# A change to a kernel

A Trainium2 kernel in raw Bass. Each change is traced through the code before it is run; then its result is given, and at the end why.

## The inputs

The reference program's inputs, by name, type and shape:

~~~text
x: float32 [50000, 160]
src: int32 [50000]
dst: int32 [50000]
edge_attr_32: float32 [50000, 32]
node_vec1: float32 [50000, 1]
L0_gnn_W1: float32 [64, 8, 64]
L0_gnn_W2: float32 [32, 8, 64]
L0_gnn_W3: float32 [64, 8, 32]
L0_gnn_W4: float32 [32, 8, 32]
L0_gnn_Wm: float32 [160, 160]
L0_gnn_bm: float32 [160]
L0_gnn_Wu: float32 [320, 160]
L0_gnn_bu: float32 [160]
~~~

## The kernel

This version passes the check below.

~~~python
from contextlib import ExitStack
import concourse.bass as bass
from concourse import mybir
F32 = mybir.dt.float32
BF16 = mybir.dt.bfloat16
I32 = mybir.dt.int32
U32 = mybir.dt.uint32
ALU = mybir.AluOpType
ACT = mybir.ActivationFunctionType
P = 128
TILES = 4
GE = P * TILES
D = 160
NS, NV, DE = 64, 32, 32
NQ = 12
NPROD = 22
USES = 7
EPS = 1e-5
def shift(group, by, m=2):
    j, u = group
    return j + (u + by) // m, (u + by) % m
def number(group, m=2):
    return group[0] * m + group[1]
def at_least(group, least, m=2):
    return not isinstance(group[0], int) or number(group, m) >= least
def run_slots(engine, slot, first, last, loop_from, loop_to, m=2):
    assert loop_from % m == 0 and loop_to % m == 0
    for s in range(first, loop_from):
        slot((s // m, s % m))
    with engine.Fori(loop_from // m, loop_to // m) as j:
        for u in range(m):
            slot((j, u))
    for s in range(loop_to, last):
        slot((s // m, s % m))
def build(nc, x, dst_idx, src_idx, src_row, edge_attr, w1, w2, w3, w4, wm_t, wu, bu, ident, select,
          sum_select, lower, trash, out):
    n_nodes = x.shape[0]
    n_groups = dst_idx.shape[0]
    n_rows = (n_nodes + 2 * P - 1) // P * P
    full = n_nodes // GE
    rest = (n_nodes - full * GE) // TILES
    n_out = full + (rest > 0)
    assert rest * TILES + full * GE == n_nodes
    agg = nc.dram_tensor("agg", [n_rows, D], F32, kind="Internal").ap()
    with ExitStack() as ctx:
        def sb(name, shape, dt=F32):
            return ctx.enter_context(nc.sbuf_tensor(name, shape, dt))
        def two(name, shape, dt=F32):
            return [sb(f"{name}{u}", shape, dt) for u in range(2)]
        def sem(name):
            return ctx.enter_context(nc.semaphore(name))
        ident_sb = sb("ident_sb", [P, P])
        ident_bf = sb("ident_bf", [P, P], BF16)
        select_sb = sb("select_sb", [3 * DE, NQ * P], BF16)
        sum_sb = sb("sum_sb", [P, NV])
        lower_sb = sb("lower_sb", [P, P])
        trash_sb = sb("trash_sb", [P, TILES])
        ones_bf = sb("ones_bf", [P, 1], BF16)
        w1_sb = sb("w1_sb", [P, 4, NS])
        w2_sb = sb("w2_sb", [P, 2, NS])
        w3_sb = sb("w3_sb", [P, P])
        w4_sb = sb("w4_sb", [P, 2, NV])
        wc_s = sb("wc_s", [P, D])
        wc_v = sb("wc_v", [97, D])
        wux_a = sb("wux_a", [P, D])
        wux_b = sb("wux_b", [33, D])
        zeros = sb("zeros", [P, 14 * D])
        dst_sb = two("dst_sb", [P, TILES], I32)
        src_sb = two("src_sb", [P, TILES], I32)
        row_sb = two("row_sb", [P, TILES, P], I32)
        e_sb = two("e_sb", [P, TILES, DE])
        e_low = sb("e_low", [P, TILES, DE])
        e3 = two("e3", [P, TILES, 3, DE], BF16)
        xg = two("xg", [P, TILES, D])
        spread = sb("spread", [P, TILES, 4, P])
        eT = two("eT", [3 * DE, GE], BF16)
        XY = two("XY", [P, 6, GE])
        prod = two("prod", [P, NPROD, GE])
        S_sb = two("S_sb", [P, GE])
        V_sb = two("V_sb", [97, GE])
        same = two("same", [P, TILES, P])
        same_low = two("same_low", [P, TILES, P], BF16)
        msg = two("msg", [P, TILES, D])
        summed = two("summed", [P, 2, 2 * D + 2])
        to_trash = sb("to_trash", [P, TILES])
        moved = sb("moved", [P, TILES])
        row_idx = two("row_idx", [P, TILES], I32)
        stage = prod[0][:, :, :].rearrange("p n e -> p (n e)")
        wm_a, wm_b = stage[:, 0:225], stage[0:32, 225:450]
        wu2_a, wu2_b = stage[:, 450:610], stage[0:32, 610:770]
        select_st = stage[0:3 * DE, 1024:1024 + NQ * P]
        nodes = prod[0][:, :, :].rearrange("p n e -> p (n e)")
        nodes2 = prod[1][:, :, :].rearrange("p n e -> p (n e)")
        xn = [nodes[:, b * 640:(b + 1) * 640] for b in range(4)]
        an = [nodes[:, (4 + b) * 640:(5 + b) * 640] for b in range(4)]
        yn = [nodes[:, (8 + b) * 640:(9 + b) * 640] for b in range(4)]
        on = [nodes2[:, b * 640:(b + 1) * 640] for b in range(4)]
        xTa = [nodes2[:, 2560 + b * GE:2560 + (b + 1) * GE] for b in range(2)]
        xTb = [nodes2[0:33, 3584 + b * GE:3584 + (b + 1) * GE] for b in range(2)]
        stats = two("stats", [P, TILES, 6])
        mv = two("mv", [P, TILES, 2])
        eps_sb = sb("eps_sb", [P, 1])
        std = two("std", [P, TILES])
        rstd = two("rstd", [P, TILES])
        shift_n = two("shift_n", [P, TILES])
        ps = ctx.enter_context(nc.psum_tensor("ps", [P, 8, 512], F32))
        M_BANK, S_BANK, V_BANK, T_BANK, E_BANK = 0, 2, 3, 4, 6
        msg_ps = ps[:, M_BANK:M_BANK + 2, 0:2 * D]
        sum_ps = ps[:, M_BANK:M_BANK + 2, 0:2 * D + 2]
        consts_in = sem("consts_in")
        table_zero = sem("table_zero")
        dst_e_in = [sem(f"dst_e_in{u}") for u in range(2)]
        src_in = [sem(f"src_in{u}") for u in range(2)]
        x_gathered = [sem(f"x_gathered{u}") for u in range(2)]
        scattered = sem("scattered")
        nodes_in = [sem(f"nodes_in{b}") for b in range(4)]
        nodes_out = [sem(f"nodes_out{b}") for b in range(4)]
        e_rests = sem("e_rests")
        parts_added_pool = sem("parts_added_pool")
        same_low_done = sem("same_low_done")
        pool_passed = sem("pool_passed")
        wc_ready = sem("wc_ready")
        t_ready = sem("t_ready")
        e_ready = sem("e_ready")
        S_ready = sem("S_ready")
        V_ready = sem("V_ready")
        msg_ready = sem("msg_ready")
        summed_ready = sem("summed_ready")
        xT_ready = sem("xT_ready")
        upd_ready = sem("upd_ready")
        x_spread = sem("x_spread")
        e_rounded = sem("e_rounded")
        scaled = sem("scaled")
        t_free = sem("t_free")
        S_copied = sem("S_copied")
        V_copied = sem("V_copied")
        msg_copied = sem("msg_copied")
        summed_copied = sem("summed_copied")
        xT_copied = sem("xT_copied")
        std_done = sem("std_done")
        normed = sem("normed")
        setup_done = sem("setup_done")
        wc_copied = sem("wc_copied")
        multiplied = sem("multiplied")
        parts_added_dve = sem("parts_added_dve")
        same_done = sem("same_done")
        idx_step = sem("idx_step")
        ones_set = sem("ones_set")
        ln_step = sem("ln_step")
        dve_passed = sem("dve_passed")
        rstd_step = sem("rstd_step")
        LN = 9
        ZEROINGS = n_rows // P // 14
        DVE_SETUP = 10
        def hold(engine, passed):
            engine.sem_inc(passed, 1)
        block = ctx.enter_context(nc.Block())
        @block.sync
        def _(sp):
            for to, frm in (
                (select_st, select), (wm_a, wm_t[0:P, :]), (wm_b, wm_t[P:D, :]),
                (wu2_a, wu[D:D + P, :]), (wu2_b, wu[D + P:2 * D, :]),
                (ident_sb[:, :], ident), (sum_sb[:, :], sum_select), (lower_sb[:, :], lower),
                (trash_sb[:, :], trash), (wux_a[:, :], wu[0:P, :]), (wux_b[0:32, :], wu[P:D, :]),
                (wux_b[32:33, :], bu), (w3_sb[:, :], w3), (w4_sb[:, :, :], w4),
            ):
                sp.dma_start(to, frm).then_inc(consts_in, 16)
            sp.dma_start(w1_sb[:, :, :], w1).then_inc(consts_in, 16)
            sp.dma_start(w2_sb[:, :, :], w2).then_inc(consts_in, 16)
            def load_dst_e(g):
                if at_least(g, 2):
                    sp.wait_ge(x_gathered[g[1]], g[0] * 64)
                    sp.wait_ge(e_rests, number(g) * 2 - 2)
                sp.dma_start(dst_sb[g[1]][:, :], dst_idx[number(g), :, :]).then_inc(dst_e_in[g[1]], 16)
                sp.dma_start(e_sb[g[1]][:, :, :], edge_attr[number(g), :, :, :]).then_inc(dst_e_in[g[1]], 16)
            def load_src(g):
                if at_least(g, 2):
                    sp.wait_ge(idx_step, number(g) * 3 - 3)
                sp.dma_start(src_sb[g[1]][:, :], src_idx[number(g), :, :]).then_inc(src_in[g[1]], 16)
                sp.dma_start(row_sb[g[1]][:, :, :],
                             src_row[number(g), :, :].to_broadcast([P, GE])
                             .rearrange("p (s e) -> p s e", s=TILES)).then_inc(src_in[g[1]], 16)
            def slot(s):
                if not isinstance(s[0], int) or 0 <= number(s) + 3 < n_groups:
                    load_dst_e(shift(s, 3))
                if not isinstance(s[0], int) or 0 <= number(s) < n_groups:
                    load_src(s)
            run_slots(sp, slot, -3, n_groups, 2, (n_groups - 3) // 2 * 2)
            sp.wait_ge(scattered, 16 * TILES * n_groups)
            def load_nodes(c, parts):
                if at_least(c, 4, 4):
                    sp.wait_ge(ln_step, number(c, 4) * LN - 4 * LN + 1)
                b = c[1]
                rows = number(c, 4) * GE
                for to, frm in ((xn[b], x), (an[b], agg)):
                    sp.dma_start(to[0:parts, :],
                                 frm[bass.ds(rows, parts * TILES), :].rearrange("(p s) d -> p (s d)", s=TILES)
                                 ).then_inc(nodes_in[b], 16)
            def node_slot(c):
                parts = rest if isinstance(c[0], int) and number(c, 4) == full else P
                load_nodes(c, parts)
            run_slots(sp, node_slot, 0, n_out, 4, full // 4 * 4, 4)
        @block.gpsimd
        def _(pool):
            def gather(g, q):
                if q == 0:
                    pool.wait_ge(dst_e_in[g[1]], g[0] * 32 + 32)
                    if at_least(g, 2):
                        pool.wait_ge(x_spread, number(g) * 4 - 4)
                hold(pool, pool_passed)
                nc.gpsimd.indirect_dma_start(
                    xg[g[1]][:, q, :], None, x,
                    bass.IndirectOffsetOnAxis(dst_sb[g[1]][:, q:q + 1].bitcast(U32), 0)
                ).then_inc(x_gathered[g[1]], 16)
            def e_rest(g, step):
                pool.wait_ge(e_rounded, number(g) * 2 + step + 1)
                high, mid, low = (e3[g[1]][:, :, k, :] for k in range(3))
                if step == 0:
                    if at_least(g, 1):
                        pool.wait_ge(e_rests, number(g) * 2)
                    nc.gpsimd.tensor_tensor(e_low[:, :, :], e_sb[g[1]][:, :, :], high, ALU.subtract).then_inc(e_rests, 1)
                else:
                    pool.wait_ge(e_rests, number(g) * 2 + 1)
                    nc.gpsimd.tensor_tensor(low, e_low[:, :, :], mid, ALU.subtract).then_inc(e_rests, 1)
            def add_parts(g, step):
                if step == 0:
                    pool.wait_ge(multiplied, number(g) * NQ + NQ + 2)
                else:
                    pool.wait_ge(parts_added_pool, number(g) * 2 + 1)
                total = prod[g[1]][:, 16, :]
                nc.gpsimd.tensor_tensor(total, total, prod[g[1]][:, 18 + 2 * step, :],
                                        ALU.add).then_inc(parts_added_pool, 1)
            def mask_same(g):
                pool.wait_ge(same_done, number(g) + 1)
                if at_least(g, 2):
                    pool.wait_ge(summed_ready, number(g) - 1)
                nc.gpsimd.tensor_tensor(same_low[g[1]][:, :, :], same[g[1]][:, :, :],
                                        lower_sb[:, :].unsqueeze(1).to_broadcast([P, TILES, P]),
                                        ALU.mult).then_inc(same_low_done, 1)
            def scatter(g, q):
                if q == 0:
                    pool.wait_ge(summed_copied, number(g) + 1)
                    pool.wait_ge(idx_step, number(g) * 3 + 3)
                if at_least(g, 1) or q:
                    pool.wait_ge(scattered, number(g) * 64 + q * 16)
                else:
                    pool.wait_ge(table_zero, 16 * ZEROINGS)
                hold(pool, pool_passed)
                nc.gpsimd.indirect_dma_start(
                    agg, bass.IndirectOffsetOnAxis(row_idx[g[1]][:, q:q + 1].bitcast(U32), 0),
                    summed[g[1]][:, q // 2, q % 2 * D:(q % 2 + 1) * D], None, compute_op=ALU.add).then_inc(scattered, 16)
            pool.wait_ge(consts_in, 16 * 16)
            def slot(s):
                live = lambda d: not isinstance(s[0], int) or 0 <= number(s) + d < n_groups
                for q in range(TILES):
                    if live(-3):
                        scatter(shift(s, -3), q)
                    if live(2):
                        gather(shift(s, 2), q)
                    if q < 2 and live(-1):
                        add_parts(shift(s, -1), q)
                    if q == 2 and live(-1):
                        mask_same(shift(s, -1))
                    if q % 2 == 1 and live(2):
                        e_rest(shift(s, 2), q // 2)
            run_slots(pool, slot, -2, n_groups + 3, 4, (n_groups - 2) // 2 * 2)
            def node_slot(c):
                n = number(c, 4)
                parts = rest if isinstance(n, int) and n == full else P
                pool.wait_ge(normed, n + 1)
                hold(pool, pool_passed)
                pool.dma_start(out[bass.ds(n * GE, parts * TILES), :].rearrange("(p s) d -> p (s d)", s=TILES),
                               on[c[1]][0:parts, :]).then_inc(nodes_out[c[1]], 16)
            run_slots(pool, node_slot, 0, n_out, 4, full // 4 * 4, 4)
            for b in range(4):
                pool.wait_ge(nodes_out[b], 16 * ((n_out - b + 3) // 4))
        @block.scalar
        def _(act):
            act.wait_ge(consts_in, 16 * 16)
            half = 0.5 ** 0.5
            nc.scalar.mul(w1_sb[:, :, :], w1_sb[:, :, :], half / (64 * 8) ** 0.5).then_inc(scaled, 1)
            nc.scalar.mul(w2_sb[:, :, :], w2_sb[:, :, :], half / (3 * 32 * 8) ** 0.5).then_inc(scaled, 1)
            nc.scalar.mul(w3_sb[:, :], w3_sb[:, :], half / (64 * 8) ** 0.5).then_inc(scaled, 1)
            nc.scalar.mul(w4_sb[:, :, :], w4_sb[:, :, :], half / (32 * 8) ** 0.5).then_inc(scaled, 1)
            act.sem_inc(t_free, 2)
            def spread_x(g, k):
                if k == 0:
                    act.wait_ge(x_gathered[g[1]], g[0] * 64 + 64)
                    if at_least(g, 1):
                        act.wait_ge(t_ready, number(g) * USES - USES + 5)
                    frm = xg[g[1]][:, :, 0:NS].unsqueeze(2).to_broadcast([P, TILES, 2, NS])
                    to = spread[:, :, 0, :].rearrange("p q (r a) -> p q r a", r=2)
                else:
                    frm = xg[g[1]][:, :, NS + k - 1:D:3].unsqueeze(2).to_broadcast([P, TILES, 4, NV])
                    to = spread[:, :, k, :].rearrange("p q (r a) -> p q r a", r=4)
                nc.scalar.activation(to, frm, ACT.Copy).then_inc(x_spread, 1)
            def evacuate(g, k):
                if k == 0 and at_least(g, 2):
                    act.wait_ge(multiplied, number(g) * NQ - NQ + 2)
                act.wait_ge(t_ready, number(g) * USES + k + 1)
                bank = ps[:, T_BANK + (g[1] * USES + k) % 2, :]
                if k == 0:
                    to, frm = eT[g[1]][:, :], bank.bitcast(BF16)[0:3 * DE, 0:GE]
                else:
                    to, frm = XY[g[1]][:, k - 1, :], bank
                nc.scalar.activation(to, frm, ACT.Copy).then_inc(t_free, 1)
            def round_e(g, step):
                if step == 0:
                    act.wait_ge(dst_e_in[g[1]], g[0] * 32 + 32)
                    if at_least(g, 2):
                        act.wait_ge(t_ready, number(g) * USES - 2 * USES + 1)
                else:
                    act.wait_ge(e_rests, number(g) * 2 + 1)
                nc.scalar.activation(e3[g[1]][:, :, step, :], (e_low if step else e_sb[g[1]])[:, :, :],
                                     ACT.Copy).then_inc(e_rounded, 1)
            def zero_table(first, last):
                for k in range(first, last):
                    act.dma_start(agg.rearrange("(p k r) d -> p k (r d)", p=P, r=14)[:, k, :],
                                  zeros[:, :]).then_inc(table_zero, 16)
            def copy_S(g):
                act.wait_ge(S_ready, number(g) + 1)
                if at_least(g, 2):
                    act.wait_ge(msg_ready, number(g) - 1)
                nc.scalar.activation(S_sb[g[1]][:, :], ps[:, S_BANK, :], ACT.Copy).then_inc(S_copied, 1)
            def copy_V(g):
                act.wait_ge(V_ready, number(g) + 1)
                if at_least(g, 2):
                    act.wait_ge(msg_ready, number(g) - 1)
                nc.scalar.activation(V_sb[g[1]][0:96, :], ps[0:96, V_BANK, :], ACT.Copy).then_inc(V_copied, 1)
            def copy_msg(g):
                act.wait_ge(msg_ready, number(g) + 1)
                if at_least(g, 2):
                    act.wait_ge(summed_ready, number(g) - 1)
                nc.scalar.activation(msg[g[1]][:, :, :].rearrange("p (a b) d -> p a (b d)", a=2), msg_ps,
                                     ACT.Copy).then_inc(msg_copied, 1)
            def copy_summed(g):
                act.wait_ge(summed_ready, number(g) + 1)
                if at_least(g, 2):
                    act.wait_ge(scattered, number(g) * 64 - 64)
                nc.scalar.activation(summed[g[1]][:, :, :], sum_ps, ACT.Copy).then_inc(summed_copied, 1)
            def slot(s):
                live = lambda d: not isinstance(s[0], int) or 0 <= number(s) + d < n_groups
                if isinstance(s[0], int) and -1 <= number(s) < 3:
                    zero_table(ZEROINGS * (number(s) + 1) // 4, ZEROINGS * (number(s) + 2) // 4)
                if live(0):
                    evacuate(s, 5)
                    evacuate(s, 6)
                if live(2):
                    round_e(shift(s, 2), 0)
                if live(-2):
                    copy_msg(shift(s, -2))
                if live(1):
                    for k in range(4):
                        spread_x(shift(s, 1), k)
                if live(-2):
                    copy_summed(shift(s, -2))
                if live(2):
                    round_e(shift(s, 2), 1)
                if live(-1):
                    copy_V(shift(s, -1))
                    copy_S(shift(s, -1))
                if live(1):
                    for k in range(5):
                        evacuate(shift(s, 1), k)
            act.wait_ge(setup_done, 1)
            run_slots(act, slot, -2, n_groups + 2, 4, (n_groups - 2) // 2 * 2)
            def node_slot(c):
                n, b = number(c, 4), c[1]
                parts = rest if isinstance(n, int) and n == full else P
                if not isinstance(n, int) or n < n_out:
                    act.wait_ge(xT_ready, n + 1)
                    if at_least(c, 2, 4):
                        act.wait_ge(upd_ready, n - 1)
                    nc.scalar.activation(xTa[b % 2].rearrange("k (s p) -> k s p", s=TILES)[:, :, 0:parts],
                                         ps[:, 4 + b % 2, :].rearrange("k (s p) -> k s p", s=TILES)[:, :, 0:parts],
                                         ACT.Copy).then_inc(xT_copied, 1)
                    nc.scalar.activation(xTb[b % 2][0:32].rearrange("k (s p) -> k s p", s=TILES)[:, :, 0:parts],
                                         ps[0:32, 6 + b % 2, :].rearrange("k (s p) -> k s p", s=TILES)[:, :, 0:parts],
                                         ACT.Copy).then_inc(xT_copied, 1)
                if at_least(c, 2, 4):
                    d = shift(c, -2, 4)
                    m, b = number(d, 4), d[1]
                    parts = rest if isinstance(m, int) and m == full else P
                    act.wait_ge(rstd_step, m * 2 + 2)
                    if at_least(d, 4, 4):
                        act.wait_ge(nodes_out[b], d[0] * 16)
                    for q in range(TILES):
                        last = nc.scalar.activation(on[b][0:parts, q * D:(q + 1) * D], yn[b][0:parts, q * D:(q + 1) * D],
                                                    ACT.Identity, bias=shift_n[b % 2][0:parts, q:q + 1],
                                                    scale=rstd[b % 2][0:parts, q:q + 1])
                    last.then_inc(normed, 1)
                if at_least(c, 1, 4) and not (isinstance(n, int) and n > n_out):
                    d = shift(c, -1, 4)
                    m, v = number(d, 4), d[1] % 2
                    parts = rest if isinstance(m, int) and m == full else P
                    act.wait_ge(ln_step, m * LN + LN)
                    if at_least(d, 2, 4):
                        act.wait_ge(rstd_step, m * 2 - 2)
                    nc.scalar.activation(std[v][0:parts], mv[v][0:parts, :, 1], ACT.Sqrt,
                                         bias=eps_sb[0:parts, :]).then_inc(std_done, 1)
            run_slots(act, node_slot, 0, n_out + 2, 8, full // 4 * 4, 4)
        @block.vector
        def _(dve):
            nc.vector.memset(zeros[:, :], 0.0).then_inc(setup_done, 1)
            nc.vector.memset(ones_bf[:, :], 1.0).then_inc(setup_done, 1)
            nc.vector.memset(eps_sb[:, :], EPS).then_inc(setup_done, 1)
            for u in range(2):
                nc.vector.memset(V_sb[u][96:97, :], 1.0).then_inc(setup_done, 1)
            dve.wait_ge(consts_in, 16 * 16)
            nc.vector.tensor_copy(ident_bf[:, :], ident_sb[:, :]).then_inc(setup_done, 1)
            nc.vector.tensor_copy(select_sb[:, :], select_st).then_inc(setup_done, 1)
            nc.vector.scalar_tensor_tensor(wux_a[:, 0:P], ident_sb[:, :], 2.0, wux_a[:, 0:P],
                                           ALU.mult, ALU.add).then_inc(setup_done, 1)
            nc.vector.scalar_tensor_tensor(wux_b[0:32, P:D], ident_sb[0:32, 0:32], 2.0, wux_b[0:32, P:D],
                                           ALU.mult, ALU.add).then_inc(setup_done, 1)
            dve.wait_ge(wc_ready, 1)
            nc.vector.tensor_copy(wc_s[:, :], ps[:, M_BANK, 0:D]).then_inc(wc_copied, 1)
            nc.vector.tensor_copy(wc_v[:, :], ps[0:97, M_BANK + 1, 0:D]).then_inc(wc_copied, 1)
            dve.wait_ge(setup_done, DVE_SETUP - 1)
            nc.vector.memset(to_trash[:, :], 0.0).then_inc(setup_done, 1)
            dve.sem_inc(multiplied, 2)
            def multiply(g, q):
                if q == 0:
                    if at_least(g, 2):
                        dve.wait_ge(S_ready, number(g) - 1)
                        dve.wait_ge(V_ready, number(g) - 1)
                    dve.wait_ge(t_free, number(g) * USES + 4)
                if q == 4:
                    dve.wait_ge(t_free, number(g) * USES + 7)
                if q == 6:
                    dve.wait_ge(t_free, number(g) * USES + 9)
                dve.wait_ge(e_ready, number(g) * NQ + q + 1)
                tiles = XY[g[1]]
                if q < 4:
                    count, first, frm = 1, q, tiles[:, 0:1, :]
                elif q < 6:
                    count, first, frm = 3, 4 + 3 * (q - 4), tiles[:, 1:4, :]
                else:
                    fours, i = divmod(q - 6, 3)
                    step = 4 + fours - (1 + i)
                    count, first, frm = 2, 10 + 2 * (q - 6), tiles[:, 1 + i:4 + fours + 1:step, :]
                edge = ps[:, E_BANK + q % 2, :].unsqueeze(1).to_broadcast([P, count, GE])
                nc.vector.tensor_tensor(prod[g[1]][:, first:first + count, :], frm, edge,
                                        ALU.mult).then_inc(multiplied, 1)
            def add_parts(g, step):
                if step == 0:
                    dve.wait_ge(multiplied, number(g) * NQ + 9 + 2)
                else:
                    dve.wait_ge(parts_added_dve, number(g) * 2 + 1)
                total = prod[g[1]][:, 10, :]
                nc.vector.tensor_tensor(total, total, prod[g[1]][:, 12 + 2 * step, :],
                                        ALU.add).then_inc(parts_added_dve, 1)
            def find_same(g):
                dve.wait_ge(src_in[g[1]], g[0] * 32 + 32)
                if at_least(g, 2):
                    dve.wait_ge(summed_ready, number(g) - 1)
                nc.vector.tensor_tensor(same[g[1]][:, :, :], row_sb[g[1]][:, :, :],
                                        src_sb[g[1]][:, :].unsqueeze(2).to_broadcast([P, TILES, P]),
                                        ALU.is_equal).then_inc(same_done, 1)
            def rows(g, step):
                n = number(g)
                if step == 1:
                    dve.wait_ge(idx_step, n * 3 + 1)
                    dve.wait_ge(summed_copied, n + 1)
                    nc.vector.scalar_tensor_tensor(moved[:, :].rearrange("p (a b) -> p a b", a=2),
                                                   summed[g[1]][:, :, 2 * D:2 * D + 2], 1.0,
                                                   to_trash[:, :].rearrange("p (a b) -> p a b", a=2),
                                                   ALU.min, ALU.mult).then_inc(idx_step, 1)
                    return
                if step == 2:
                    dve.wait_ge(idx_step, n * 3 + 2)
                    if at_least(g, 2):
                        dve.wait_ge(scattered, n * 64 - 64)
                    nc.vector.tensor_tensor(row_idx[g[1]][:, :], moved[:, :], src_sb[g[1]][:, :],
                                            ALU.add).then_inc(idx_step, 1)
                    return
                if at_least(g, 1):
                    dve.wait_ge(idx_step, n * 3)
                dve.wait_ge(src_in[g[1]], g[0] * 32 + 32)
                nc.vector.tensor_tensor(to_trash[:, :], trash_sb[:, :], src_sb[g[1]][:, :],
                                        ALU.subtract).then_inc(idx_step, 1)
            dve.wait_ge(setup_done, DVE_SETUP)
            def slot(s):
                live = lambda d: not isinstance(s[0], int) or 0 <= number(s) + d < n_groups
                for q in range(NQ):
                    if live(0):
                        multiply(s, q)
                    if q < 2 and live(-1):
                        add_parts(shift(s, -1), q)
                    if q == 0 and live(-1):
                        find_same(shift(s, -1))
                    if 6 <= q <= 8 and live(-2):
                        rows(shift(s, -2), q - 6)
            run_slots(dve, slot, 0, n_groups + 2, 4, n_groups // 2 * 2)
            dve.wait_ge(scattered, 16 * TILES * n_groups)
            for b in range(2):
                nc.vector.memset(xTb[b][32:33, :], 1.0).then_inc(ones_set, 1)
            def node_slot(c):
                n, b = number(c, 4), c[1]
                parts = rest if isinstance(n, int) and n == full else P
                if not isinstance(n, int) or n < n_out:
                    dve.wait_ge(upd_ready, n + 1)
                    dve.wait_ge(nodes_in[b], c[0] * 32 + 32)
                    if at_least(c, 4, 4):
                        dve.wait_ge(normed, n - 3)
                    y, st, m = yn[b][0:parts], stats[b % 2][0:parts], mv[b % 2][0:parts]
                    nc.vector.tensor_tensor(y.rearrange("p (a e) -> p a e", a=2),
                                            ps[0:parts, 2 * (b % 2):2 * (b % 2) + 2, 0:2 * D],
                                            an[b][0:parts].rearrange("p (a e) -> p a e", a=2),
                                            ALU.add).then_inc(ln_step, 1)
                if at_least(c, 1, 4):
                    d = shift(c, -1, 4)
                    k, v = number(d, 4), d[1] % 2
                    some = rest if isinstance(k, int) and k == full else P
                    dve.wait_ge(std_done, k + 1)
                    if at_least(d, 2, 4):
                        dve.wait_ge(normed, k - 1)
                    nc.vector.reciprocal(rstd[v][0:some], std[v][0:some]).then_inc(rstd_step, 1)
                    dve.wait_ge(rstd_step, k * 2 + 1)
                    nc.vector.scalar_tensor_tensor(shift_n[v][0:some], mv[v][0:some, :, 0], -1.0,
                                                   rstd[v][0:some], ALU.mult, ALU.mult).then_inc(rstd_step, 1)
                if not isinstance(n, int) or n < n_out:
                    dve.wait_ge(ln_step, n * LN + 1)
                    for q in range(TILES):
                        nc.vector.bn_stats(st[:, q, :], y[:, q * D:(q + 1) * D]).then_inc(ln_step, 1)
                    if at_least(c, 2, 4):
                        dve.wait_ge(rstd_step, n * 2 - 2)
                    for q in range(TILES):
                        dve.wait_ge(ln_step, n * LN + 2 + q)
                        hold(dve, dve_passed)
                        nc.vector.bn_aggr(m[:, q, :], st[:, q, :]).then_inc(ln_step, 1)
            run_slots(dve, node_slot, 0, n_out + 1, 4, full // 4 * 4, 4)
        @block.tensor
        def _(pe):
            pe.wait_ge(consts_in, 16 * 16)
            nc.tensor.matmul(ps[:, M_BANK, 0:D], wm_a[:, 0:P], wu2_a, start=True, stop=False)
            nc.tensor.matmul(ps[:, M_BANK, 0:D], wm_b[:, 0:P], wu2_b, start=False, stop=True)
            nc.tensor.matmul(ps[0:97, M_BANK + 1, 0:D], wm_a[:, P:225], wu2_a, start=True, stop=False)
            nc.tensor.matmul(ps[0:97, M_BANK + 1, 0:D], wm_b[:, P:225], wu2_b, start=False,
                             stop=True).then_inc(wc_ready, 1)
            pe.wait_ge(wc_copied, 2)
            pe.wait_ge(setup_done, DVE_SETUP)
            pe.wait_ge(scaled, 4)
            def bank_free(g, k):
                pe.wait_ge(t_free, number(g) * USES + k + 1)
            def transpose_x(g, k):
                pe.wait_ge(x_spread, number(g) * 4 + k + 1)
                bank_free(g, k + 1)
                for q in range(TILES):
                    last = nc.tensor.transpose(ps[:, T_BANK + (g[1] * USES + k + 1) % 2, q * P:(q + 1) * P],
                                               spread[:, q, k, :], ident_sb[:, :])
                last.then_inc(t_ready, 1)
            def transpose_e(g):
                pe.wait_ge(e_rests, number(g) * 2 + 2)
                bank_free(g, 0)
                bank = ps[:, T_BANK + g[1] * USES % 2, :].bitcast(BF16)
                for q in range(TILES):
                    last = nc.tensor.transpose(bank[0:3 * DE, q * P:(q + 1) * P],
                                               e3[g[1]][:, q, :, :].rearrange("p k c -> p (k c)"), ident_bf[:, :])
                last.then_inc(t_ready, 1)
            def times_w3(g, h):
                bank_free(g, 5 + h)
                nc.tensor.matmul(ps[:, T_BANK + (g[1] * USES + 5 + h) % 2, :], w3_sb[64 * h:64 * h + 64, :],
                                 XY[g[1]][64 * h:64 * h + 64, 0, :], start=True, stop=True).then_inc(t_ready, 1)
            def replicate(g, q):
                if q == 0:
                    pe.wait_ge(t_free, number(g) * USES + 3)
                pe.wait_ge(multiplied, number(g) * NQ + q + 1)
                nc.tensor.matmul(ps[:, E_BANK + q % 2, :], select_sb[:, q * P:(q + 1) * P], eT[g[1]][:, :],
                                 start=True, stop=True).then_inc(e_ready, 1)
            def contract(g, n):
                if n == 0:
                    pe.wait_ge(multiplied, number(g) * NQ + NQ + 2)
                    if at_least(g, 1):
                        pe.wait_ge(V_copied, number(g))
                        pe.wait_ge(S_copied, number(g))
                if n == 4:
                    pe.wait_ge(parts_added_dve, number(g) * 2 + 2)
                    pe.wait_ge(parts_added_pool, number(g) * 2 + 2)
                def scalars(quarter, k, half, start, stop):
                    tile, w = (k, w1_sb[:, k, :]) if k < 4 else (10 + 6 * (k - 4), w2_sb[:, k - 4, :])
                    return nc.tensor.matmul(ps[32 * quarter:32 * quarter + 32, S_BANK, :], w[:, 32 * half:32 * half + 32],
                                            prod[g[1]][:, tile, :], start=start, stop=stop)
                for i in range(3):
                    if n >= 4:
                        scalars(i, 3 * (n - 4) + i, 1, n == 4, n == 5)
                        continue
                    tile, w = (4 + 3 * n + i, w4_sb[:, n, :]) if n < 2 else (11 + 2 * (3 * (n - 2) + i), sum_sb[:, :])
                    vectors = nc.tensor.matmul(ps[32 * i:32 * i + 32, V_BANK, :], w, prod[g[1]][:, tile, :],
                                               start=n == 0, stop=n == 3)
                if n == 3:
                    vectors.then_inc(V_ready, 1)
                last = scalars(3, n, 0, n == 0, n == 5)
                if n == 5:
                    last.then_inc(S_ready, 1)
            def messages(g, first):
                pe.wait_ge(S_copied, number(g) + 1)
                pe.wait_ge(V_copied, number(g) + 1)
                if at_least(g, 1):
                    pe.wait_ge(summed_copied, number(g))
                for q in (first, first + 1):
                    to = msg_ps[:, q // 2, q % 2 * D:(q % 2 + 1) * D]
                    nc.tensor.matmul(to, S_sb[g[1]][:, q * P:(q + 1) * P], wc_s[:, :], start=True, stop=False)
                    last = nc.tensor.matmul(to, V_sb[g[1]][:, q * P:(q + 1) * P], wc_v[:, :], start=False, stop=True)
                if first:
                    last.then_inc(msg_ready, 1)
            def sum_same(g):
                pe.wait_ge(msg_copied, number(g) + 1)
                pe.wait_ge(same_done, number(g) + 1)
                pe.wait_ge(same_low_done, number(g) + 1)
                for q in range(TILES):
                    nc.tensor.matmul(msg_ps[:, q // 2, q % 2 * D:(q % 2 + 1) * D], same[g[1]][:, q, :],
                                     msg[g[1]][:, q, :], start=True, stop=True)
                for q in range(TILES):
                    last = nc.tensor.matmul(sum_ps[:, q // 2, 2 * D + q % 2:2 * D + q % 2 + 1], same_low[g[1]][:, q, :], ones_bf[:, :],
                                            start=True, stop=True)
                last.then_inc(summed_ready, 1)
            def slot(s):
                live = lambda d: not isinstance(s[0], int) or 0 <= number(s) + d < n_groups
                before, two_before, after = shift(s, -1), shift(s, -2), shift(s, 1)
                for q in range(NQ):
                    if live(0):
                        replicate(s, q)
                    if q == 0 and live(0):
                        times_w3(s, 0)
                        times_w3(s, 1)
                    if live(-2):
                        if q in (1, 2):
                            messages(two_before, 2 * (q - 1))
                        if q == 4:
                            sum_same(two_before)
                    if live(-1) and 3 <= q <= 8:
                        contract(before, q - 3)
                    if live(1):
                        if q == 9:
                            transpose_e(after)
                        for k in {9: (0,), 10: (1, 2), 11: (3,)}.get(q, ()):
                            transpose_x(after, k)
            run_slots(pe, slot, -1, n_groups + 2, 4, (n_groups - 1) // 2 * 2)
            pe.wait_ge(scattered, 16 * TILES * n_groups)
            pe.wait_ge(ones_set, 2)
            def node_slot(c):
                n, b = number(c, 4), c[1]
                if not isinstance(n, int) or n < n_out:
                    parts = rest if isinstance(n, int) and n == full else P
                    pe.wait_ge(nodes_in[b], c[0] * 32 + 32)
                    if at_least(c, 2, 4):
                        pe.wait_ge(xT_copied, n * 2 - 2)
                    for q in range(TILES):
                        row = xn[b][0:parts, q * D:(q + 1) * D]
                        nc.tensor.transpose(ps[:, 4 + b % 2, q * P:q * P + parts], row[:, 0:P],
                                            ident_sb[0:parts, 0:parts])
                        last = nc.tensor.transpose(ps[0:32, 6 + b % 2, q * P:q * P + parts], row[:, P:D],
                                                   ident_sb[0:parts, 0:parts])
                    last.then_inc(xT_ready, 1)
                if at_least(c, 1, 4):
                    c = shift(c, -1, 4)
                    n, b = number(c, 4), c[1]
                    parts = rest if isinstance(n, int) and n == full else P
                    pe.wait_ge(xT_copied, n * 2 + 2)
                    if at_least(c, 2, 4):
                        pe.wait_ge(ln_step, n * LN - 2 * LN + 1)
                    for q in range(TILES):
                        to = ps[0:parts, 2 * (b % 2) + q // 2, q % 2 * D:(q % 2 + 1) * D]
                        nc.tensor.matmul(to, xTa[b % 2][:, q * P:q * P + parts], wux_a[:, :], start=True, stop=False)
                        last = nc.tensor.matmul(to, xTb[b % 2][:, q * P:q * P + parts], wux_b[:, :],
                                                start=False, stop=True)
                    last.then_inc(upd_ready, 1)
            run_slots(pe, node_slot, 0, n_out + 1, 4, full // 4 * 4, 4)
def constants(n_nodes):
    import numpy as np
    r = np.arange(P)
    component = np.zeros((NQ, P), np.int64)
    for k in range(4):
        component[k] = 2 * k + r // 64
    for f in range(2):
        component[4 + f] = 4 * f + r // 32
        for i in range(3):
            component[6 + 3 * f + i] = 8 + 3 * (4 * f + r // 32) + i
    select = (np.arange(3 * DE)[:, None] % DE == component.reshape(1, -1)).astype(np.float32)
    sum_select = (r[:, None] % NV == np.arange(NV)[None, :]).astype(np.float32)
    lower = (r[:, None] < r[None, :]).astype(np.float32)
    trash = np.repeat((n_nodes + r)[:, None], TILES, 1).astype(np.float32)
    return {"ident": np.eye(P, dtype=np.float32), "select": select, "sum_select": sum_select,
            "lower": lower, "trash": trash}
def kernel(x, src, dst, edge_attr_32, node_vec1, L0_gnn_W1, L0_gnn_W2, L0_gnn_W3, L0_gnn_W4,
           L0_gnn_Wm, L0_gnn_bm, L0_gnn_Wu, L0_gnn_bu):
    import numpy as np
    import concourse.bacc as bacc
    from concourse.bass_utils import run_bass_kernel_spmd
    x, src, dst, e = (np.asarray(a) for a in (x, src, dst, edge_attr_32))
    W1, W2, W3, W4, Wm, bm, Wu, bu = (np.asarray(a) for a in (
        L0_gnn_W1, L0_gnn_W2, L0_gnn_W3, L0_gnn_W4, L0_gnn_Wm, L0_gnn_bm, L0_gnn_Wu, L0_gnn_bu))
    n_nodes, n_edges = x.shape[0], src.shape[0]
    groups = (n_edges + GE - 1) // GE
    pad = groups * GE - n_edges
    src_p = np.concatenate([src, np.full(pad, n_nodes, src.dtype)])
    dst_p = np.concatenate([dst, np.zeros(pad, dst.dtype)])
    e_p = np.concatenate([e, np.zeros((pad, DE), e.dtype)])
    vec = 64 + 3 * np.arange(NV)[None, :] + np.arange(3)[:, None]
    rows = np.concatenate([Wm[32:64]] * 3 + [Wm[0:32], Wm[vec.reshape(-1)], bm[None, :]])
    arrays = {
        "x": x,
        "dst_idx": dst_p.reshape(groups, P, TILES),
        "src_idx": src_p.reshape(groups, P, TILES),
        "src_row": src_p.reshape(groups, P, TILES).transpose(0, 2, 1).reshape(groups, 1, GE),
        "edge_attr": e_p.reshape(groups, P, TILES, DE),
        "w1": W1.transpose(1, 0, 2).reshape(4, P, NS).transpose(1, 0, 2),
        "w2": W2.transpose(1, 0, 2).reshape(2, P, NS).transpose(1, 0, 2),
        "w3": W3.reshape(64, 2, P).transpose(1, 0, 2).reshape(P, P),
        "w4": W4.transpose(1, 0, 2).reshape(2, P, NV).transpose(1, 0, 2),
        "wm_t": rows.T,
        "wu": Wu,
        "bu": bu.reshape(1, D),
        **constants(n_nodes),
    }
    nc = bacc.Bacc("TRN2", target_bir_lowering=False, num_devices=1)
    feeds, aps = {}, []
    for name, a in arrays.items():
        a = np.ascontiguousarray(a)
        feeds[f"in_{name}"] = a
        aps.append(nc.dram_tensor(f"in_{name}", a.shape, mybir.dt.from_np(a.dtype), kind="ExternalInput").ap())
    out = nc.dram_tensor("out", [n_nodes, D], F32, kind="ExternalOutput").ap()
    build(nc, *aps, out)
    result = run_bass_kernel_spmd(nc, [feeds], core_ids=[0])
    return result.results[0]["out"]
~~~

## The check

Each version is built for the chip and then run in the instruction-level simulator with its race detector on. The run must end, and the outputs must be finite and agree with the reference within bounds. A version can fail by a data race, a semaphore race, a deadlock, NaN or inf, wrong values, a read of memory that it has not written, or a refusal by the build. The simulator fills memory that was never written with NaN and refuses most reads of bytes that still belong to an earlier tile.

## Change 1, to the kernel above

~~~diff
--- before.py
+++ after.py
@@ -173,6 +173,11 @@
                     sp.wait_ge(e_rests, number(g) * 2 - 2)
                 sp.dma_start(dst_sb[g[1]][:, :], dst_idx[number(g), :, :]).then_inc(dst_e_in[g[1]], 16)
                 sp.dma_start(e_sb[g[1]][:, :, :], edge_attr[number(g), :, :, :]).then_inc(dst_e_in[g[1]], 16)
+            def zero_table(k):
+                if k >= 2:
+                    sp.wait_ge(table_zero, 16 * (k - 1))
+                sp.dma_start(agg.rearrange("(p k r) d -> p k (r d)", p=P, r=14)[:, k, :],
+                             zeros[:, :]).then_inc(table_zero, 16)
             def load_src(g):
                 if at_least(g, 2):
                     sp.wait_ge(idx_step, number(g) * 3 - 3)
@@ -185,7 +190,11 @@
                     load_dst_e(shift(s, 3))
                 if not isinstance(s[0], int) or 0 <= number(s) < n_groups:
                     load_src(s)
-            run_slots(sp, slot, -3, n_groups, 2, (n_groups - 3) // 2 * 2)
+                if isinstance(s[0], int) and number(s) < 4:
+                    for k in range(ZEROINGS * (number(s) + 3) // 7, ZEROINGS * (number(s) + 4) // 7):
+                        zero_table(k)
+            sp.wait_ge(setup_done, 1)
+            run_slots(sp, slot, -3, n_groups, 4, (n_groups - 3) // 2 * 2)
             sp.wait_ge(scattered, 16 * TILES * n_groups)
             def load_nodes(c, parts):
                 if at_least(c, 4, 4):
@@ -313,10 +322,6 @@
                     act.wait_ge(e_rests, number(g) * 2 + 1)
                 nc.scalar.activation(e3[g[1]][:, :, step, :], (e_low if step else e_sb[g[1]])[:, :, :],
                                      ACT.Copy).then_inc(e_rounded, 1)
-            def zero_table(first, last):
-                for k in range(first, last):
-                    act.dma_start(agg.rearrange("(p k r) d -> p k (r d)", p=P, r=14)[:, k, :],
-                                  zeros[:, :]).then_inc(table_zero, 16)
             def copy_S(g):
                 act.wait_ge(S_ready, number(g) + 1)
                 if at_least(g, 2):
@@ -340,17 +345,19 @@
                 nc.scalar.activation(summed[g[1]][:, :, :], sum_ps, ACT.Copy).then_inc(summed_copied, 1)
             def slot(s):
                 live = lambda d: not isinstance(s[0], int) or 0 <= number(s) + d < n_groups
-                if isinstance(s[0], int) and -1 <= number(s) < 3:
-                    zero_table(ZEROINGS * (number(s) + 1) // 4, ZEROINGS * (number(s) + 2) // 4)
                 if live(0):
                     evacuate(s, 5)
                     evacuate(s, 6)
                 if live(2):
                     round_e(shift(s, 2), 0)
+                if live(1):
+                    evacuate(shift(s, 1), 0)
+                    for k in range(2):
+                        spread_x(shift(s, 1), k)
                 if live(-2):
                     copy_msg(shift(s, -2))
                 if live(1):
-                    for k in range(4):
+                    for k in range(2, 4):
                         spread_x(shift(s, 1), k)
                 if live(-2):
                     copy_summed(shift(s, -2))
@@ -358,11 +365,13 @@
                     round_e(shift(s, 2), 1)
                 if live(-1):
                     copy_V(shift(s, -1))
+                if live(1):
+                    evacuate(shift(s, 1), 1)
+                if live(-1):
                     copy_S(shift(s, -1))
                 if live(1):
-                    for k in range(5):
+                    for k in range(2, 5):
                         evacuate(shift(s, 1), k)
-            act.wait_ge(setup_done, 1)
             run_slots(act, slot, -2, n_groups + 2, 4, (n_groups - 2) // 2 * 2)
             def node_slot(c):
                 n, b = number(c, 4), c[1]
@@ -377,8 +386,17 @@
                     nc.scalar.activation(xTb[b % 2][0:32].rearrange("k (s p) -> k s p", s=TILES)[:, :, 0:parts],
                                          ps[0:32, 6 + b % 2, :].rearrange("k (s p) -> k s p", s=TILES)[:, :, 0:parts],
                                          ACT.Copy).then_inc(xT_copied, 1)
-                if at_least(c, 2, 4):
+                if at_least(c, 2, 4) and not (isinstance(n, int) and n > n_out + 1):
                     d = shift(c, -2, 4)
+                    m, v = number(d, 4), d[1] % 2
+                    some = rest if isinstance(m, int) and m == full else P
+                    act.wait_ge(ln_step, m * LN + LN)
+                    if at_least(d, 2, 4):
+                        act.wait_ge(rstd_step, m * 2 - 2)
+                    nc.scalar.activation(std[v][0:some], mv[v][0:some, :, 1], ACT.Sqrt,
+                                         bias=eps_sb[0:some, :]).then_inc(std_done, 1)
+                if at_least(c, 3, 4):
+                    d = shift(c, -3, 4)
                     m, b = number(d, 4), d[1]
                     parts = rest if isinstance(m, int) and m == full else P
                     act.wait_ge(rstd_step, m * 2 + 2)
@@ -389,16 +407,7 @@
                                                     ACT.Identity, bias=shift_n[b % 2][0:parts, q:q + 1],
                                                     scale=rstd[b % 2][0:parts, q:q + 1])
                     last.then_inc(normed, 1)
-                if at_least(c, 1, 4) and not (isinstance(n, int) and n > n_out):
-                    d = shift(c, -1, 4)
-                    m, v = number(d, 4), d[1] % 2
-                    parts = rest if isinstance(m, int) and m == full else P
-                    act.wait_ge(ln_step, m * LN + LN)
-                    if at_least(d, 2, 4):
-                        act.wait_ge(rstd_step, m * 2 - 2)
-                    nc.scalar.activation(std[v][0:parts], mv[v][0:parts, :, 1], ACT.Sqrt,
-                                         bias=eps_sb[0:parts, :]).then_inc(std_done, 1)
-            run_slots(act, node_slot, 0, n_out + 2, 8, full // 4 * 4, 4)
+            run_slots(act, node_slot, 0, n_out + 3, 8, full // 4 * 4, 4)
         @block.vector
         def _(dve):
             nc.vector.memset(zeros[:, :], 0.0).then_inc(setup_done, 1)
@@ -483,14 +492,14 @@
             def slot(s):
                 live = lambda d: not isinstance(s[0], int) or 0 <= number(s) + d < n_groups
                 for q in range(NQ):
+                    if q in (1, 5) and live(-1):
+                        add_parts(shift(s, -1), q // 5)
+                    if q == 3 and live(-1):
+                        find_same(shift(s, -1))
+                    if q in (3, 8, 11) and live(-2):
+                        rows(shift(s, -2), (3, 8, 11).index(q))
                     if live(0):
                         multiply(s, q)
-                    if q < 2 and live(-1):
-                        add_parts(shift(s, -1), q)
-                    if q == 0 and live(-1):
-                        find_same(shift(s, -1))
-                    if 6 <= q <= 8 and live(-2):
-                        rows(shift(s, -2), q - 6)
             run_slots(dve, slot, 0, n_groups + 2, 4, n_groups // 2 * 2)
             dve.wait_ge(scattered, 16 * TILES * n_groups)
             for b in range(2):
@@ -498,6 +507,17 @@
             def node_slot(c):
                 n, b = number(c, 4), c[1]
                 parts = rest if isinstance(n, int) and n == full else P
+                if at_least(c, 2, 4):
+                    d = shift(c, -2, 4)
+                    k, v = number(d, 4), d[1] % 2
+                    some = rest if isinstance(k, int) and k == full else P
+                    dve.wait_ge(std_done, k + 1)
+                    if at_least(d, 2, 4):
+                        dve.wait_ge(normed, k - 1)
+                    nc.vector.reciprocal(rstd[v][0:some], std[v][0:some]).then_inc(rstd_step, 1)
+                    dve.wait_ge(rstd_step, k * 2 + 1)
+                    nc.vector.scalar_tensor_tensor(shift_n[v][0:some], mv[v][0:some, :, 0], -1.0,
+                                                   rstd[v][0:some], ALU.mult, ALU.mult).then_inc(rstd_step, 1)
                 if not isinstance(n, int) or n < n_out:
                     dve.wait_ge(upd_ready, n + 1)
                     dve.wait_ge(nodes_in[b], c[0] * 32 + 32)
@@ -508,18 +528,6 @@
                                             ps[0:parts, 2 * (b % 2):2 * (b % 2) + 2, 0:2 * D],
                                             an[b][0:parts].rearrange("p (a e) -> p a e", a=2),
                                             ALU.add).then_inc(ln_step, 1)
-                if at_least(c, 1, 4):
-                    d = shift(c, -1, 4)
-                    k, v = number(d, 4), d[1] % 2
-                    some = rest if isinstance(k, int) and k == full else P
-                    dve.wait_ge(std_done, k + 1)
-                    if at_least(d, 2, 4):
-                        dve.wait_ge(normed, k - 1)
-                    nc.vector.reciprocal(rstd[v][0:some], std[v][0:some]).then_inc(rstd_step, 1)
-                    dve.wait_ge(rstd_step, k * 2 + 1)
-                    nc.vector.scalar_tensor_tensor(shift_n[v][0:some], mv[v][0:some, :, 0], -1.0,
-                                                   rstd[v][0:some], ALU.mult, ALU.mult).then_inc(rstd_step, 1)
-                if not isinstance(n, int) or n < n_out:
                     dve.wait_ge(ln_step, n * LN + 1)
                     for q in range(TILES):
                         nc.vector.bn_stats(st[:, q, :], y[:, q * D:(q + 1) * D]).then_inc(ln_step, 1)
@@ -529,7 +537,7 @@
                         dve.wait_ge(ln_step, n * LN + 2 + q)
                         hold(dve, dve_passed)
                         nc.vector.bn_aggr(m[:, q, :], st[:, q, :]).then_inc(ln_step, 1)
-            run_slots(dve, node_slot, 0, n_out + 1, 4, full // 4 * 4, 4)
+            run_slots(dve, node_slot, 0, n_out + 2, 4, full // 4 * 4, 4)
         @block.tensor
         def _(pe):
             pe.wait_ge(consts_in, 16 * 16)
@@ -625,16 +633,20 @@
                         times_w3(s, 0)
                         times_w3(s, 1)
                     if live(-2):
-                        if q in (1, 2):
-                            messages(two_before, 2 * (q - 1))
+                        if q == 2:
+                            messages(two_before, 0)
+                    if q == 2 and live(1):
+                        transpose_e(after)
+                    if live(-1):
+                        for k in {4: (0,), 5: (1,), 6: (2,), 7: (3,), 9: (4, 5)}.get(q, ()):
+                            contract(before, k)
+                    if live(-2):
                         if q == 4:
+                            messages(two_before, 2)
+                        if q == 5:
                             sum_same(two_before)
-                    if live(-1) and 3 <= q <= 8:
-                        contract(before, q - 3)
                     if live(1):
-                        if q == 9:
-                            transpose_e(after)
-                        for k in {9: (0,), 10: (1, 2), 11: (3,)}.get(q, ()):
+                        for k in {7: (0,), 10: (1, 2), 11: (3,)}.get(q, ()):
                             transpose_x(after, k)
             run_slots(pe, slot, -1, n_groups + 2, 4, (n_groups - 1) // 2 * 2)
             pe.wait_ge(scattered, 16 * TILES * n_groups)
~~~

### Trace

1. Hunks in order.
 - SP gains `zero_table(k)`, which touches `agg`, `zeros` and `table_zero` and has a throttle wait from k = 2. It runs in slots -3..3, after a new `sp.wait_ge(setup_done, 1)`, and the SP loop starts at 4.
 - ACT loses its zeroing and its `setup_done` wait.
 - ACT's slot moves `evacuate(g+1,0)` and `spread_x` 0 and 1 before `copy_msg`, and `evacuate(g+1,1)` between `copy_V` and `copy_S`.
 - ACT's node slot does std for n-2 and the output for n-3, with last n_out+3.
 - DVE moves `add_parts` to q = 1 and 5, `find_same` to q = 3, and `rows` to q = 3, 8, 11, each before `multiply`.
 - DVE's node slot does rstd for n-2 first, with last n_out+2.
 - PE moves `messages` to q = 2 and 4, `sum_same` to 5, `contract` to 4, 5, 6, 7, 9, 9, `transpose_e` to 2, and `transpose_x` k = 0 to 7.

2. Removed ACT wait. `setup_done >= 1` covered only `zeros`, the first DVE memset. ACT no longer reads `zeros`. `eps_sb` is read by the Sqrt only after `ln_step`, long after `DVE_SETUP`. On SP the new wait precedes every read of `zeros`, and that DVE memset waits on nothing, so SP starts.

3. Zeroing coverage. For slots -3..3 the range is `ZEROINGS*(number+3)//7` to `ZEROINGS*(number+4)//7`. That runs from 0 to ZEROINGS with no gap. `isinstance(s[0], int)` excludes the loop, which starts at 4. The pool's first scatter still waits for `16 * ZEROINGS`, the whole sum, so `agg` is ordered.

4. Does the throttle name one increment? With ZEROINGS at least 3: DMA 0 and DMA 1 are issued with no wait, each adding 16 to `table_zero`. Before DMA 2 comes `sp.wait_ge(table_zero, 16 * (k - 1))`, that is 16, while 32 are outstanding. DMA 0 may supply the 16, or DMA 1 may, or a mixture of engine completions.
 At k = 3 the wait is 32 with up to 48 issued, and the same ambiguity repeats at every later k. Both DMAs leave from SP, but the Trainium skill on DMA states that completion is not FIFO per issuing engine, and warns that two in-flight DMAs sharing a semaphore let a wait pass through the later one's partial counts.
 No line waits for DMA 0 before DMA 1 is issued. The data effect is harmless, as nothing is reused on that wait. The semaphore itself is left with a wait that different increments can meet.

5. Is this already a habit of the kernel? `consts_in` waits for all 256. `dst_e_in[u]` and `src_in[u]` are split by parity, and each next load is held by a consumer semaphore. `scatter` waits for each prior scatter in full. `nodes_in` and `nodes_out` have four semaphores. None waits for a part of what is outstanding, so the new wait is of a new kind.

6. How many zeroings are there? ZEROINGS is `n_rows // P // 14`. Below 3 the wait is never emitted. The node count of 50000 gives n_rows 50176 and ZEROINGS 28.

7. T banks. Order of `t_ready` for PE: w3(g,0), w3(g,1) at q = 0, e(g+1) at q = 2, x0 at 7, x1 and x2 at 10, x3 at 11. That is still use order 5, 6, 0, 1, 2, 3, 4. `bank_free(g+1,0)` wants 7g+8 with the initial 2, so `evacuate(g,5)` is done. x1 wants evacuate 0, x2 evacuate 1, x3 evacuate 2. ACT issues 0, then 1 after `copy_V`, then 2 after `copy_S`. The counts agree.

8. Does the early `evacuate(g+1,0)` overwrite a live `eT`? It waits for `multiplied >= 12g+2`, so every multiply of g-1 is complete and its replicates have read that parity. XY of the same parity is covered by this too.

9. Cycle test, middle slot g.
 - ACT evacuate(g+1,0) needs PE q = 2, which needs multiply(g,0) and messages(g-2), whose copies are in ACT slot g-1.
 - copy_msg(g-2) needs PE q = 4: multiply(g,2) and contract(g-1,0), with V and S copies of g-2 from slot g-1.
 - copy_summed(g-2) needs `sum_same` at q = 5, after multiply(g,3). DVE's q = 3 `find_same(g-1)` needs SP's `load_src(g-1)`, which needs idx_step 3(g-2), that is rows(g-3) in DVE slot g-1.
 - DVE q = 8 waits for `summed_copied` g-1; ACT gets there without multiply 8.
 - copy_V needs contract 3 at q = 7, and evacuate 1 follows x0 at q = 7. copy_S needs q = 9, after multiply(g,7) and both part adds.
 - Of ACT's slot g, Pool's e_rest(g+2,0) needs only the early round. No wait points back.

10. First and last trips. At slot 0 the g-1 and g-2 pieces are dead. In DVE slots n_groups and n_groups+1 the multiplies are dead but add, find and rows remain at distinct q, in idx_step order. Tile 10 is added in place only after its multiplies, and `contract` n = 4 waits for both adders. Contract n = 2, 3 read odd tiles 11 to 21, untouched by the adds.

11. Node phase. DVE slot n does rstd(n-2), which needs std from ACT slot n; that needs `ln_step` 9(n-2)+9 from DVE slot n-2. Before it ACT needs xT from PE slot n, and PE waits for add(n-3) at most. bn_aggr(n) rewrites `mv` after `rstd_step >= 2n-2`, so rstd(n-2) is complete. add(n) waits for normed n-3, given by ACT slot n-1's output(n-4). rstd[v] for k waits for normed k-1, given in ACT slot k+1. Last trips: std at n_out+1, output at n_out+2, DVE rstd at n_out+1. All stay within the new limits, and the loop at 8 satisfies each `at_least`.

12. Weighing. The re-pipelining closes on counts; its riskiest access is the early `eT` write, closed by the `multiplied` wait. The remaining fault is step 4: `sp.wait_ge(table_zero, 16 * (k - 1))` with two DMAs in flight on one semaphore. It is met in the prologue, before any scatter. The forecast is a semaphore race, less certain because the wait protects no data.

Verdict before the run: it fails with a semaphore race (chance of passing: 38 in 100).

### Result

The version failed with a semaphore race.

~~~text
SemaphoreRace: SP (I-74) waits for semaphore $101 table_zero >= 16, which can be met by SP (I-71) (incremented it to 16) and also by SP (I-72) (incremented it to 32): on hardware the wait may pass after either.
~~~

## Trying a fix

Step 4 found it: I-74 is DMA 2's wait for `table_zero` >= 16, and I-71 and I-72 are zeroings 0 and 1, both in flight. A repair needs one unfinished DMA per semaphore; one semaphore per parity keeps two in flight. A separate ordering fault is patched too.

~~~diff
--- before.py
+++ after.py
@@ -109,5 +109,5 @@
         sum_ps = ps[:, M_BANK:M_BANK + 2, 0:2 * D + 2]
         consts_in = sem("consts_in")
-        table_zero = sem("table_zero")
+        table_zero = [sem(f"table_zero{u}") for u in range(2)]
         dst_e_in = [sem(f"dst_e_in{u}") for u in range(2)]
         src_in = [sem(f"src_in{u}") for u in range(2)]
@@ -176,7 +176,7 @@
             def zero_table(k):
                 if k >= 2:
-                    sp.wait_ge(table_zero, 16 * (k - 1))
+                    sp.wait_ge(table_zero[k % 2], 16 * (k // 2))
                 sp.dma_start(agg.rearrange("(p k r) d -> p k (r d)", p=P, r=14)[:, k, :],
-                             zeros[:, :]).then_inc(table_zero, 16)
+                             zeros[:, :]).then_inc(table_zero[k % 2], 16)
             def load_src(g):
                 if at_least(g, 2):
@@ -191,6 +191,6 @@
                 if not isinstance(s[0], int) or 0 <= number(s) < n_groups:
                     load_src(s)
-                if isinstance(s[0], int) and number(s) < 4:
-                    for k in range(ZEROINGS * (number(s) + 3) // 7, ZEROINGS * (number(s) + 4) // 7):
+                if isinstance(s[0], int) and number(s) < 3:
+                    for k in range(ZEROINGS * (number(s) + 3) // 6, ZEROINGS * (number(s) + 4) // 6):
                         zero_table(k)
             sp.wait_ge(setup_done, 1)
@@ -254,5 +254,6 @@
                     pool.wait_ge(scattered, number(g) * 64 + q * 16)
                 else:
-                    pool.wait_ge(table_zero, 16 * ZEROINGS)
+                    pool.wait_ge(table_zero[0], 16 * ((ZEROINGS + 1) // 2))
+                    pool.wait_ge(table_zero[1], 16 * (ZEROINGS // 2))
                 hold(pool, pool_passed)
                 nc.gpsimd.indirect_dma_start(
~~~

Each throttle wait now counts every issued DMA of its parity, and Pool counts both totals. A hidden cycle is cut too: slot 3's zeroing followed `load_src(3)`, which needs `idx_step` 6 at DVE q = 11; `multiply(3, 10)` needs PE past `contract(2, 4)`, which needs Pool's `add_parts(2)`, behind the first scatter's wait for all zeroing. Six shares end in slot 2, before any scatter. The remaining risk is another reordered wait. Chance of passing: 87 in 100.

The patched version passed the check.

The run confirms the patched version whole; it was not run on a chip. It cures the race: each throttle wait counts every zeroing issued on its semaphore, and two still overlap. "A repair needs one unfinished DMA per semaphore" is stricter than the rule: dropping the throttle would serve, and so would one semaphore with a wait for everything issued on it before each pair of zeroings. The six-share hunk gives up slot 3's share; zeroing ahead of the loads in slot 3 is another place. No run tested it alone.

## Why change 1 failed

One wait must not be satisfiable by different increments. That is the message's own rule, and the Trainium skill's DMA page gives the hardware ground: in-flight DMAs on one semaphore fill each other's counts. In the passing kernel ACT issued every zeroing without a throttle, and only Pool waited, for the full total.

The second rule is that work which a consumer awaits must not stand behind a wait which that consumer has to release behind its own wait for that work. ACT's last share stood at the head of its slot 2, ahead of all waits of that slot. Change 1 put the last share behind a load that waits, through DVE and PE, for Pool. By the code that closes a cycle; no run showed it.

By the code a chip would keep correct data as far as the throttle goes: `zeros` is written once, the zeroings write separate slices, and the first scatter waits for all (chip run: not run). The cycle would stop a chip too.

The trace in hindsight. The forecast of a semaphore race was right, and step 4 decided it; its 32 of up to 48 at k = 3 also recounts.

Step 9 tested a middle slot, and its "No wait points back" does not hold in SP's slot 3, where the zeroing follows `load_src(3)`. Step 12's "The re-pipelining closes on counts" and "The remaining fault is step 4" fall with it. This is read from the code, since the race ended the run first.

Step 10 is false in "add, find and rows remain at distinct q": `find_same` and `rows` step 0 both sit at q = 3, and in slot n_groups+1 only `rows` is live, because `live(-1)` then tests n_groups. The `idx_step` order it drew from this still holds.

Step 6's count is borne out: the wait was emitted, so ZEROINGS is at least 3. The patched version keeps the order of steps 7, 8 and 11 and passed with it.

To carry over. When a throttle wait is added to DMAs sharing one semaphore, count what has been issued on it at that point: a wait for less than the whole can be met by either transfer, unless the increments that it leaves out are ordered after the wait or after the increments that it counts. Give each in-flight slot its own semaphore, wait for everything issued, or order the transfers. When work moves to another queue, trace the waits ahead of it in the first slots too, not only in a middle slot.
